# A change to a kernel

A Trainium2 kernel in raw Bass. Each change is traced through the code before it is run; then its result is given, and at the end why.

## The inputs

The reference program's inputs, by name, type and shape:

~~~text
x: float32 [16, 64, 256]
ctx_1024: float32 [16, 1601, 256]
L0_xattn_Wq: float32 [256, 256]
L0_xattn_bq: float32 [256]
L0_xattn_Wk: float32 [256, 256]
L0_xattn_bk: float32 [256]
L0_xattn_Wv: float32 [256, 256]
L0_xattn_bv: float32 [256]
L0_xattn_Wo: float32 [256, 256]
L0_xattn_bo: float32 [256]
L0_xattn_w1: float32 [64, 3]
L0_xattn_b1: float32 [64]
L0_xattn_w2: float32 [64, 64]
L0_xattn_b2: float32 [64]
L0_xattn_w3: float32 [1, 64]
L0_xattn_b3: float32 [1]
L0_attn_ln_g: float32 [256]
L0_attn_ln_b: float32 [256]
L0_attn_mix_w: float32 [256, 1, 3]
L0_attn_mix_b: float32 [256]
L0_attn_Wi: float32 [256, 256]
L0_attn_bi: float32 [256]
L0_attn_Wsin: float32 [256, 64]
L0_attn_bsin: float32 [64]
L0_attn_Wd: float32 [256, 64]
L0_attn_bd: float32 [64]
L0_attn_Wsel: float32 [256, 64]
L0_attn_bsel: float32 [64]
L0_attn_Wso: float32 [64, 256]
L0_attn_bso: float32 [256]
L0_attn_Wg: float32 [256, 256]
L0_attn_bg: float32 [256]
L0_attn_Wout: float32 [256, 256]
L0_attn_bout: float32 [256]
L0_ffn_w_gate: float32 [704, 256]
L0_ffn_w_up: float32 [704, 256]
L0_ffn_w_down: float32 [256, 704]
~~~

## The kernel

This version passes the check below. Parts that the changes do not touch are left out, as marked.

~~~python
from contextlib import ExitStack
import concourse.bass as bass
from concourse import mybir
ALU = mybir.AluOpType
ACT = mybir.ActivationFunctionType
AX = mybir.AxisListType
F32 = mybir.dt.float32
F32R = mybir.dt.float32r
I32 = mybir.dt.int32
P = 128
B = 16
SQ = 64
D = 256
DB = D // P
NTOK = B * SQ
TILES = NTOK // P
H = 16
HD = D // H
SK = 1601
NPAIR = H // 2
PPB = NPAIR // DB
QT4 = H // 4
RT = P // PPB
CH = [(0, 400), (400, 400), (800, 400), (1200, 401)]
NCH = len(CH)
CW = max(w for _, w in CH)
KTILES = (SK + P - 1) // P
KLAST = SK - (KTILES - 1) * P
GW = 4 * P
S1U = NCH * NPAIR
VU = (KTILES + 1) // 2
S2U = VU * PPB
DH = 64
SD = 64
FF = 704
FT = (FF + P - 1) // P
FLAST = FF - (FT - 1) * P
FC = FF // 2
QB = 16
EPS = 1e-5
NPR = 5
VR = D + D // 2
NKF = 2
LOG_T_MAX = 2.302585092994046
LOG_T_MIN = -LOG_T_MAX
STEPS = S1U
HALF = P // 2
def before(u):
    return (u - 3, 0) if u >= 3 else ((S1U - 3, S1U - 2, S1U - 1)[(u + 1) % 3], 1)
PJ_PLAN = [(2, ("k", 4, 0)), (5, ("v", 4, 0)), (7, ("k", 5, 0)), (9, ("v", 5, 0)), (10, ("m",)), (12, ("k", 6, 0)),
           (14, ("v", 6, 0)), (17, ("k", 0, 1)), (19, ("v", 0, 1)), (21, ("k", 1, 1)), (23, ("v", 1, 1)),
           (25, ("k", 2, 1)), (27, ("v", 2, 1)), (29, ("k", 3, 1)), (31, ("v", 3, 1))]
N_M = sum(w[0] == "m" for _, w in PJ_PLAN)
N_OLD = sum(w[0] != "m" and w[-1] == 0 for _, w in PJ_PLAN)
N_NEW = len(PJ_PLAN) - N_M - N_OLD
CTX_AT = {3: (5, 0), 7: (6, 0), 10: (0, 1), 15: (1, 1), 20: (2, 1), 24: (3, 1), 28: (4, 1)}
UNTIL = [(lo + w - 1) // (2 * P) for lo, w in CH]
S2_AT = [14 + v for v in range(S2U)]
STATS_AT = [1, 3, 7, 9]
MLP_AT = {4: 0, 5: 1, 6: 2}
N_MLP = len(MLP_AT)
W_AT, GELU_AT, C_AT = 2, 5, 8
FIN_AT = [12, 13]
COL = {}
for _n, _w in [("bq", 2), ("bk", 2), ("bv", 2), ("b1", 1), ("b2", 1), ("b3", 1), ("ln_g", 2), ("ln_b", 2),
               ("mix_w", 6), ("mix_b", 2), ("bi", 2), ("bsin", 1), ("bd", 1), ("bsel", 1), ("bso", 2), ("bg", 2)]:
    COL[_n] = sum(w for _, w in COL.values()), _w
NCOL = sum(w for _, w in COL.values())
NCST = 4
QN = 10
WQ_CALLS = 6
WT_USES = 9
TL_USES = 15
NCONST, NLATE = 11 + 2 + 16, 8
SC_DIFF, SC_SUMS, SC_VAR, SC_CLIP, SC_N = 2, 5, 15, 16, 22
FIN_PV, FIN_N = 4, 8
SETUP_HALVES = 6
SETUP_MV = SETUP_LN = SETUP_HALVES + 2 * TILES
WQ_SLOT = {0: {6: 0, 12: 1, 18: 2, 24: 3}, 1: {10: 4, 16: 5}}
W_SLOT = {1: {12: 0, 14: 1, 16: 2, 18: 3, 21: 4, 24: 5}, 2: {12: 6, 14: 7, 16: 8}}
T_AT = {"wo": 15, "h_t": 21, "state": 24, "u": 26, "g": 28, "y": 30, "out": 32, "x_t": 41, "gate0": 43, "up0": 46,
        "gate1": 48, "up1": 51, "h_t0": 58, "h_t1": 60, "down": 62}
LN_AT = [17, 19, 34]
QUANT_AT = {LN_AT[2] + 1: (0, range(0, 3)), LN_AT[2] + 2: (0, range(3, 7)), LN_AT[2] + 3: (0, range(7, 10)),
            **{T_AT["up1"] + 2 + i: (1, range(2 * i, 2 * i + 2)) for i in range(5)}}
TD_STEPS = ["x1a", "x1", "bn2", "ag2", "xin", "bn3", "base", "ag3", "h0", "c1g0", "c1g1", "c2g0", "c2g1", "c3g0",
            "c3g1", "dec", "dec2", "drive", "selh", "zero", "scan", "ss", "gg", "y0", "y1", "zm", "zt", "x2a", "x2",
            "bn4", "ag4", "xn4", "gate0", "up0", "gate1", "up1", "outs"]
TD = {n: i for i, n in enumerate(TD_STEPS)}
TD_N = len(TD_STEPS)
TA_STEPS = ["ht0", "ht1", "xst", "dec", "sel", "u0", "u1", "g0", "g1", "xq", "th0", "th1", "hq0", "hq1"]
TA = {n: i for i, n in enumerate(TA_STEPS)}
TA_N = len(TA_STEPS)
class Slot:
    def __init__(self, it, r, b=None):
        self.it, self.r, self.b = it, r, b
        self.first = 1 if b is None else 0
        self.par = r % 2
        self.tail = b is None or b >= 3
    def lin(self, k, c=0):
        return self.it * (2 * k) + (2 * k * self.first + k * self.r + c)
    def tile(self, k, c=0):
        return self.it * k + (c - k + k * self.first)
    def prev(self):
        if self.b is None:
            return Slot(self.it, self.r - 1)
        return Slot((self.b - 2) // 2, 1 + (self.b - 2) % 2, self.b - 1)
    def unit(self, step, lag):
        return (self, step - lag) if step >= lag else (self.prev(), STEPS + step - lag)
    def second(self, step, lag):
        at, s = (step - lag, self)
        if at < S2_AT[0]:
            at, s = STEPS + at, self.prev()
        return s, (S2_AT.index(at) if at in S2_AT else S2U)
    def td(self, name):
        return self.tile(TD_N, 1 if name is None else TD[name] + 2)
    def ta(self, name):
        return self.tile(TA_N, TA[name] + 1)
    def tl(self, use):
        return self.tile(TL_USES, use + 1)
    def qc(self, call):
        return self.tile(2 * QN, QN * (WQ_CALLS + call + 1))
    def q32(self, off):
        return self.it * 128 + 128 * ((self.r + off) // 2 + 1 + self.first)
    def loads(self, w, off):
        return self.it * (16 * VU) + 16 * (VU * self.first + (VU * (self.r + off) + w) // 2 + 1)
    def context_at(self, step):
        return step in CTX_AT and self.has(*((-1, B - 2) if CTX_AT[step][1] else (0, B - 1)))
    def place(self, w, off):
        return (self.par + off + w) % NKF
    def has(self, lo, hi):
        return self.b is None or lo <= self.b <= hi
    def pj(self, n):
        if self.b is None:
            return self.lin(N_M + N_OLD + N_NEW, N_NEW + N_OLD + N_NEW - (N_M + N_OLD + N_NEW) + n)
        full = N_M + N_OLD + N_NEW
        if self.b == -1:
            return n
        if self.b == 0:
            return N_NEW + n
        if self.b <= B - 1:
            return N_NEW + N_OLD + N_NEW + full * (self.b - 1) + n
        return N_NEW + N_OLD + N_NEW + full * (B - 2) + N_M + N_OLD + n
    def after(self, what):
        return next(use + 1 for _, use, w in self.plan() if w == what)
    def plan(self):
        got = []
        for step, what in PJ_PLAN:
            if what[0] == "m":
                ok = self.has(1, B)
            elif what[-1] == 0:
                ok = self.has(0, B - 1)
            else:
                ok = self.has(-1, B - 2)
            if ok:
                got.append((step, self.pj(len(got)), what))
        return got
def need(eng, sem, value):
    if isinstance(value, int) and value <= 0:
        return
    eng.wait_ge(sem, value)
def run(eng, slot):
    for b in (-1, 0, 1, 2):
        slot(Slot((b - 1) // 2, 1 + (b - 1) % 2, b))
    with eng.bass.Fori(0, B // 2 - 2, engines=(eng.engine,), hint_back_edge=True) as it:
        slot(Slot(it, 1))
        slot(Slot(it, 2))
    for b in range(B - 1, B + 3):
        slot(Slot((b - 1) // 2, 1 + (b - 1) % 2, b))
def build(nc, t, q_dram, out):
    ctx = ExitStack()
    with ctx:
        def sb(name, shape, dt=F32):
            return ctx.enter_context(nc.sbuf_tensor(name, shape, dt))
        def ps(name):
            return ctx.enter_context(nc.psum_tensor(name, [P, 512], F32))
        def sem(name):
            return ctx.enter_context(nc.semaphore(name))
# ... lines 179 to 202 left out
        cr = sb("cr", [P, NKF, 2, DB, 2 * P], F32R)
        kt = [sb(f"kt{i}", [P, DB, SK + 1]) for i in range(2)]
        vt = [sb(f"vt{i}", [P, KTILES * VR]) for i in range(2)]
        xs = xn = vt[0][:, 0:TILES * D].rearrange("p (a b) -> p a b", b=D)
        xnt = vt[1][:, 0:TILES * D].rearrange("p (g n) -> p g n", g=DB)
        def vblocks(i):
            return vt[i][:, :].rearrange("p (k n) -> p k n", n=3 * HD)
        def vhead(i, k, m, g, r, j):
            at = VR * k + 3 * HD * (4 * g + 2 * (r // 2) + j) + HD * (r % 2)
            return vt[i][0:m, at:at + 2 * HD]
        qbd = [sb(f"qbd{i}", [P, DB, P]) for i in range(2)]
        q2bd = sb("q2bd", [P, DB, P])
        sx = sb("sx", [P, DB, P])
        shrow = sb("shrow", [P, DB, P], F32R)
        ones_r = sb("ones_r", [P, P], F32R)
        ering = sb("ering", [P, 3, CW])
        pring = sb("pring", [P, NPR, GW])
# ... lines 220 to 242 left out
        def part(n):
            taken[0] += n
            return late[:, taken[0] - n:taken[0]]
        xt, x1, xin, h0, x2 = (part(D) for _ in range(5))
        xn4, outs = xin, h0
        mixt, ut, gt, zt, xqt = (part(DB * P).rearrange("p (a b) -> p a b", b=P) for _ in range(5))
        rows = part(2 * D).rearrange("p (a b) -> p a b", b=D)
        ht = part(DB * 2 * (SQ + 2)).rearrange("p (g b n) -> p g b n", g=DB, b=2)
        th = part(FC)
        hb = part(FF)
        qa = sb("qa", [P, 3 * D])
        hqt = qa[:, :].rearrange("p (a b) -> p a b", b=P)
        qm = sb("qm", [P, 3 * D])
        sdt = qm[0:SD, :].rearrange("p (a b) -> p a b", b=P)
        qs = sb("qs", [P, 3, 3 * D // QB])
        s1p = [ps(f"s1p{i}") for i in range(3)]
        s2p = [ps(f"s2p{i}") for i in range(2)]
        pvp = ps("pvp")
        pjp = ps("pjp")
        tlp = ps("tlp")
        consts_in = sem("consts_in")
        late_in = sem("late_in")
        xt_in = sem("xt_in")
        ctx_in = [sem(f"ctx_in{i}") for i in range(NKF)]
        ctx_hi, ctx_lo = sem("ctx_hi"), sem("ctx_lo")
        q_out = sem("q_out")
        q_in = [sem(f"q_in{i}") for i in range(2)]
        q_zero = sem("q_zero")
        ht_zero = sem("ht_zero")
        setup = sem("setup")
        setup_act = sem("setup_act")
        setup_pool = sem("setup_pool")
        setup_pe = sem("setup_pe")
        s1_full, s1_max, s1_exp, s1_sum = (sem(n) for n in ("s1_full", "s1_max", "s1_exp", "s1_sum"))
        pj_full, pj_free = sem("pj_full"), sem("pj_free")
        ks_ready = sem("ks_ready")
        mlp_full, mlp_free = sem("mlp_full"), sem("mlp_free")
        sc = sem("sc")
        w_ready, c_ready = (sem(n) for n in ("w_ready", "c_ready"))
        s2_full, s2_exp, pv_done = (sem(n) for n in ("s2_full", "s2_exp", "pv_done"))
        vt_ones = sem("vt_ones")
        fin_c = sem("fin_c")
        qc = sem("qc")
        tl_full = sem("tl_full")
        wt_full, wt_out = sem("wt_full"), sem("wt_out")
        td = sem("td")
        tg = sem("tg")
        ta = sem("ta")
        out_done = sem("out_done")
        def col(name, k=0, n=P):
            return cols[0:n, COL[name][0] + k:COL[name][0] + k + 1]
        block = ctx.enter_context(nc.Block())
        def span(start, size):
            return slice(start, start + size) if isinstance(start, int) else bass.ds(start, size)
        @block.sync
        def _(sp):
            def rowblocks(name):
                return t[name].rearrange("(c p) n -> p c n", p=P)
            sp.dma_start(xs[:, :, :], rowblocks("x")).then_inc(consts_in, 16)
            for w, n in ((wq, "wq"), (wk, "wk"), (wv, "wv")):
                sp.dma_start(w[:, :, :], rowblocks(n)).then_inc(consts_in, 16)
            for w, n in ((ident, "ident"), (blockmask, "blockmask"), (cols, "cols"),
                         (w2s, "w2"), (w3b, "w3b")):
                sp.dma_start(w[:, :], t[n]).then_inc(consts_in, 16)
            sp.dma_start(w1b[:, :, :], t["w1b"]).then_inc(consts_in, 16)
            sp.dma_start(cst[:, :], t["cst"][:, 0:NCST]).then_inc(consts_in, 16)
            head = t["cst"][:, NCST:NCST + QT4 * H].rearrange("p (g i h) -> p g i h", g=DB, i=2)
            for i in range(2):
                half = slice(HALF * i, HALF * i + HALF)
                sp.dma_start(hmask[half, :, :], head[half, :, i, :]).then_inc(consts_in, 16)
            order = t["wo"].rearrange("(g n a i e) d -> g i a e n d", g=DB, n=2, a=2, i=2)
            bias = t["cols"].rearrange("(n a i e) m -> i a e n m", n=2, a=2, i=2)
            for q in range(8):
                g, i, a = q // 4, q // 2 % 2, q % 2
                rows_ = slice(HD * q, HD * q + HD)
                lo = COL["bv"][0]
                sp.dma_start(wo[rows_, :, :], order[g, i, a, :, :, :]).then_inc(consts_in, 16)
                sp.dma_start(bvs[rows_, :, :], bias[i, a, :, :, lo:lo + DB]).then_inc(consts_in, 16)
            def load_context(w, place, batch):
                lo = 2 * P * w
                n = min(2 * P, SK - lo)
                sp.dma_start(stage[:, place, :, 0:n], t["ctx"][batch, :, lo:lo + n]
                             .rearrange("a (c p) k -> p (a c) k", p=P)).then_inc(ctx_in[place], 16)
            for w in range(NKF):
                load_context(w, w, slice(0, 1))
            sp.wait_ge(setup_act, 8)
            sp.dma_start(q_dram.rearrange("(g p) n -> p g n", p=P), qt).then_inc(q_out, 16)
            sp.wait_ge(q_out, 16)
            def load_queries(par, start):
                src = q_dram[:, span(start, SQ)].rearrange("(g r d) n -> r d g n", g=DB, d=HD)
                for r in range(2 * PPB):
                    i = r % 2
                    sp.dma_start(qbd[par][HD * r:HD * r + HD, :, SQ * i:SQ * i + SQ], src[r, :, :, :]
                                 ).then_inc(q_in[par], 16)
            sp.wait_ge(q_zero, 1)
            load_queries(0, 0)
            def slot(s):
                if s.tail and s.r == 1:
                    need(sp, wt_out, WT_USES)
                    need(sp, td, s.td(None))
                    sp.dma_start(xt[:, :], t["x"][span(s.tile(P), P), :]).then_inc(xt_in, 16)
                for w in range(VU):
                    if s.b is None or -1 <= s.b <= B - 2:
                        if w == 1 and s.has(0, B - 2):
                            if s.has(1, B):
                                need(sp, sc, s.lin(SC_N, 0))
                            load_queries(1 - s.par, s.lin(SQ, SQ))
                        if s.b != -1 or w >= NKF:
                            need(sp, ctx_lo, s.lin(VU, VU + w - 1))
                            load_context(w, s.place(w, 1), span(s.lin(1, 1), 1))
                    if w == VU - 2 and s.tail and s.r == 2:
                        need(sp, td, s.td("outs"))
                        sp.dma_start(out[span(s.tile(P), P), :], outs[:, :]).then_inc(out_done, 16)
# ... lines 356 to 362 left out
                if s.b == 2:
                    sp.wait_ge(wt_out, WT_USES)
                    sp.dma_start(rows[:, :, :], t["rows"]).then_inc(out_done, 16)
            run(sp, slot)
            sp.wait_ge(out_done, 16 * TILES + 16)
        @block.tensor
        def _(pe):
            pe.wait_ge(consts_in, 16 * NCONST)
            banks = [s1p[0], s1p[1], s1p[2], s2p[0]]
            for k in range(4):
                g, half = k % 2, k // 2
                pe.wait_ge(setup, SETUP_LN + 4 * (half + 1))
                for j in range(4):
                    mm = nc.tensor.transpose(banks[k][:, P * j:P * j + P], xn[:, 4 * half + j, P * g:P * g + P],
                                             ident[:, :])
                mm.then_inc(setup_pe, 1)
            for k in range(4):
                g, half = k % 2, k // 2
                pe.wait_ge(setup_act, 4)
                for d in range(DB):
                    mm = nc.tensor.matmul(banks[k][:, :], wq[:, d, P * g:P * g + P],
                                          xnt[:, d, 512 * half:512 * half + 512], start=(d == 0), stop=(d == DB - 1))
                mm.then_inc(setup_pe, 1)
            pe.wait_ge(setup_act, 8)
            pe.wait_ge(setup, SETUP_LN + TILES + 4)
            def project(s, use, what):
                need(pe, pj_free, use)
                if what[0] == "m":
                    need(pe, sc, s.lin(SC_N, 0))
                    for g in range(DB):
                        mm = nc.tensor.matmul(pjp[:, P * g:P * g + P], sx[:, g, :], ident[:, :], start=True, stop=True)
                    mm.then_inc(pj_full, 1)
                    return
# ... lines 396 to 399 left out
                if what[0] == "k":
                    n = 2 * P if w < VU - 1 else KLAST + KLAST % 2
                    for g in range(DB):
                        for cp, wp, d in parts:
                            mm = nc.tensor.matmul(pjp[:, 2 * P * g:2 * P * g + n], wkv[:, 0, wp, d, P * g:P * g + P],
                                                  c[:, cp, d, 0:n], start=(cp + wp + d == 0),
                                                  stop=((cp, d) == (1, 1)))
                else:
                    for j in range(min(2, KTILES - 2 * w)):
                        m = P if 2 * w + j < KTILES - 1 else KLAST
                        for cp, wp, d in parts:
                            mm = nc.tensor.matmul(pjp[0:m, D * j:D * j + D], c[:, cp, d, P * j:P * j + m],
                                                  wkv[:, 1, wp, d, :], start=(cp + wp + d == 0),
                                                  stop=((cp, d) == (1, 1)))
                mm.then_inc(pj_full, 1)
            def temperature(s, n):
                need(pe, mlp_free, s.lin(N_MLP, n - N_MLP))
                if n == 0:
                    need(pe, sc, s.lin(SC_N, SC_VAR - SC_N))
                    if s.tail:
                        need(pe, td, s.td(None if s.r == 1 else "x2a"))
                    if s.has(3, 3):
                        pe.wait_ge(wt_out, WT_USES)
                    if s.b == 2:
                        pe.wait_ge(wt_out, len(W_SLOT[1]))
                    for f in range(3):
                        mm = nc.tensor.matmul(tlp[0:DH, 0:H], w1m[:, f, :], fm[:, f, :, :].rearrange("p i h -> p (i h)"),
                                              start=(f == 0), stop=(f == 2))
                elif n == 1:
                    mm = nc.tensor.matmul(tlp[:, 0:H], w2s[:, :], hid[:, 0, :], start=True, stop=True)
                else:
                    mm = nc.tensor.matmul(tlp[:, 0:H], w3b[:, :], hid[:, 1, :], start=True, stop=True)
                mm.then_inc(mlp_full, 1)
            def scores(s, u):
                c, p = u // NPAIR, u % NPAIR
                g, r = p // PPB, p % PPB
                lo, w = CH[c]
                if u == 0:
                    need(pe, q_in[s.par], s.q32(0))
                if u == (NCH - 1) * NPAIR:
                    need(pe, ks_ready, s.lin(1, 1))
                was, back = before(u)
                need(pe, s1_exp, s.lin(S1U, was + 1 - S1U * back))
                w += c == NCH - 1
                rows = slice(RT * r, RT * r + RT)
                nc.tensor.matmul(s1p[u % 3][:, 0:w], qbd[s.par][rows, g, :], kt[s.par][rows, g, lo:lo + w],
                                 start=True, stop=True).then_inc(s1_full, 1)
            def unit2(v):
                k = 2 * (v // PPB)
                return k, (S2_AT[v] + 2) % PPB, [min(P, SK - P * (k + i)) for i in range(min(2, KTILES - k))]
            def scores2(s, units):
                for v in units:
                    k, r, ms = unit2(v)
                    rows = slice(RT * r, RT * r + RT)
                    if v == 0:
                        need(pe, pj_free, s.after(("m",)))
                    need(pe, s2_exp, s.lin(S2U, v - 1 - S2U))
                    n = len(ms)
                    nc.tensor.matmul(s2p[v % 2][0:ms[0], 0:DB * P * n], ones_r[rows, 0:ms[0]],
                                     shrow[rows, :, :].unsqueeze(1).to_broadcast([RT, n, DB, P]),
                                     start=True, stop=False, skip_group_check=True)
                for i in range(len(unit2(units[0])[2])):
                    for g in range(DB):
                        for v in units:
                            k, r, ms = unit2(v)
                            rows = slice(RT * r, RT * r + RT)
                            lo = P * (k + i)
                            at = P * (DB * i + g)
                            mm = nc.tensor.matmul(s2p[v % 2][0:ms[i], at:at + P],
                                                  kt[1 - s.par][rows, g, lo:lo + ms[i]], q2bd[rows, g, :],
                                                  start=False, stop=True, skip_group_check=True)
                            if i == len(ms) - 1 and g == DB - 1:
                                mm.then_inc(s2_full, 1)
            def values(s, v):
                k, r, ms = unit2(v)
                if v == 0:
                    need(pe, vt_ones, 2)
                    need(pe, fin_c, s.lin(FIN_N, FIN_PV - 2 * FIN_N))
                need(pe, s2_exp, s.lin(S2U, v + 1 - S2U))
                for i in range(len(ms)):
                    for g in range(DB):
                        for j in range(2):
                            q = 2 * g + j
                            at = P * (DB * i + g) + SQ * j
                            mm = nc.tensor.matmul(pvp[32 * q:32 * q + 32, SQ * r:SQ * r + SQ],
                                                  vhead(1 - s.par, k + i, ms[i], g, r, j),
                                                  pring[0:ms[i], v % NPR, at:at + SQ],
                                                  start=(v == 0 and i == 0), stop=(k + i == KTILES - 1),
                                                  skip_group_check=True)
                mm.then_inc(pv_done, 1)
            def weights(s, use):
                pe.wait_ge(mlp_free, s.lin(N_MLP, 0))
                if use == 0:
                    pe.wait_ge(late_in, 16 * NLATE)
                if use < 6:
                    raw = (gate_raw, up_raw)[use // 3]
                    pe.wait_ge(qc, QN * (2 * (use // 3) + (1 if use % 3 == 0 else 2)))
                    need(pe, wt_out, use)
                    k = use % 3
                    for d in range(DB):
                        for j in range(2):
                            mm = nc.tensor.transpose(tlp[:, 2 * P * d + P * j:2 * P * d + P * j + P],
                                                     raw[:, 2 * k + j, P * d:P * d + P], ident[:, :])
                else:
# ... lines 504 to 506 left out
                    for j in range(2):
                        m = min(P, FF - P * (2 * k + j))
                        for d in range(DB):
                            mm = nc.tensor.transpose(tlp[0:m, D * j + P * d:D * j + P * d + P],
                                                     down_raw[:, d, P * (2 * k + j):P * (2 * k + j) + m], ident[:, :])
                mm.then_inc(wt_full, 1)
            def tail(s, pos):
                def blocks(w, rhs):
                    for g in range(DB):
                        for d in range(DB):
                            last = nc.tensor.matmul(tlp[:, P * g:P * g + P], w[:, d, P * g:P * g + P], rhs[:, d, :],
                                                    start=(d == 0), stop=(d == DB - 1))
                    return last
                if pos == T_AT["wo"]:
                    need(pe, fin_c, s.lin(FIN_N, -FIN_N))
                    pe.wait_ge(wt_out, WT_USES)
                    need(pe, td, s.td(None))
                    if s.has(1, B):
                        need(pe, mlp_free, s.lin(N_MLP, 0))
                    for g in range(DB):
                        mm = nc.tensor.matmul(tlp[:, 0:D], attnt[:, g, :], wo[:, g, :], start=(g == 0),
                                              stop=(g == DB - 1))
                elif pos == T_AT["h_t"]:
                    need(pe, td, s.td("h0"))
                    for g in range(DB):
                        mm = nc.tensor.transpose(tlp[:, P * g:P * g + P], h0[:, P * g:P * g + P], ident[:, :])
                elif pos == T_AT["state"]:
                    need(pe, td, s.td("c3g1"))
                    need(pe, ta, s.ta("ht1"))
                    for k in range(3):
                        for d in range(DB):
                            mm = nc.tensor.matmul(tlp[0:SD, P * k:P * k + P], wst[:, k, d, :], mixt[:, d, :],
                                                  start=(d == 0), stop=(d == DB - 1))
                elif pos == T_AT["u"]:
# ... lines 541 to 545 left out
                elif pos == T_AT["y"]:
                    need(pe, ta, s.ta("g1"))
                    need(pe, td, s.td("ss"))
                    for g in range(DB):
                        mm = nc.tensor.matmul(tlp[:, P * g:P * g + P], wso[:, P * g:P * g + P], sdt[:, 5, :],
                                              start=True, stop=True)
                elif pos == T_AT["out"]:
                    need(pe, td, s.td("zt"))
                    for g in range(DB):
                        mm = nc.tensor.matmul(tlp[:, 0:D], zt[:, g, :], wout[:, g, :], start=(g == 0),
                                              stop=(g == DB - 1))
                elif pos == T_AT["x_t"]:
                    need(pe, qc, s.qc(0))
                    if s.has(1, B):
                        need(pe, mlp_free, s.lin(N_MLP, 0))
                    for g in range(DB):
                        mm = nc.tensor.transpose(tlp[:, P * g:P * g + P], xn4[:, P * g:P * g + P], ident[:, :])
                elif pos in (T_AT["gate0"], T_AT["gate1"]):
                    c = 0 if pos == T_AT["gate0"] else 1
                    if c == 0:
                        need(pe, ta, s.ta("xq"))
                    else:
                        need(pe, td, s.td("up0"))
                    for d in range(DB):
                        mm = nc.tensor.matmul(tlp[:, 0:FC], xqt[:, d, :], gate_t[:, d, FC * c:FC * c + FC],
                                              start=(d == 0), stop=(d == DB - 1))
                elif pos in (T_AT["up0"], T_AT["up1"]):
                    c = 0 if pos == T_AT["up0"] else 1
                    need(pe, td, s.td(("gate0", "gate1")[c]))
                    for d in range(DB):
                        mm = nc.tensor.matmul(tlp[:, 0:FC], xqt[:, d, :], up_t[:, d, FC * c:FC * c + FC],
                                              start=(d == 0), stop=(d == DB - 1))
                elif pos in (T_AT["h_t0"], T_AT["h_t1"]):
                    c = 0 if pos == T_AT["h_t0"] else 1
                    if c == 0:
                        need(pe, qc, s.qc(1))
                    else:
                        need(pe, ta, s.ta("hq0"))
                    for j in range(4 if c == 0 else 2):
                        k = 4 * c + j
                        m = P if k < FT - 1 else FLAST
                        mm = nc.tensor.transpose(tlp[0:m, P * j:P * j + P], hb[:, P * k:P * k + m], ident[:, :])
                elif pos == T_AT["down"]:
                    need(pe, ta, s.ta("hq1"))
                    for k in range(FT):
                        m = P if k < FT - 1 else FLAST
                        mm = nc.tensor.matmul(tlp[:, 0:D], hqt[0:m, k, :], down_t[0:m, k, :], start=(k == 0),
                                              stop=(k == FT - 1))
                else:
                    return
                mm.then_inc(tl_full, 1)
            def slot(s):
                plan = {step: (use, what) for step, use, what in s.plan()}
                for step in range(STEPS):
                    if step % 2 == 0:
                        if s.has(0, B - 1):
                            scores(s, step)
                            scores(s, step + 1)
                        s_, v = s.second(step, 0)
                        if s_.has(1, B) and v < S2U:
                            scores2(s_, (v, v + 1))
                        if step in MLP_AT and s.has(1, B):
                            temperature(s, MLP_AT[step])
                        s_, v = s.second(step, 2)
                        if s_.has(1, B) and v < S2U:
                            values(s_, v)
                            values(s_, v + 1)
                    if step in plan:
                        project(s, *plan[step])
                    if step % 2 == 1 and step in MLP_AT and s.has(1, B):
                        temperature(s, MLP_AT[step])
                    if s.b in W_SLOT and step in W_SLOT[s.b]:
                        weights(s, W_SLOT[s.b][step])
                    if s.tail:
                        tail(s, step + STEPS * (s.r - 1))
            run(pe, slot)
        @block.scalar
        def _(act):
            banks = [s1p[0], s1p[1], s1p[2], s2p[0]]
            for k in range(4):
                g, half = k % 2, k // 2
                act.wait_ge(setup_pe, k + 1)
                nc.scalar.activation(xnt[:, g, 512 * half:512 * half + 512], banks[k][:, :],
                                     ACT.Identity).then_inc(setup_act, 1)
            act.wait_ge(setup, SETUP_HALVES)
            for k in range(4):
                g, half = k % 2, k // 2
                act.wait_ge(setup_pe, 4 + k + 1)
                nc.scalar.activation(qt[:, g, 512 * half:512 * half + 512], banks[k][:, :], ACT.Identity,
                                     bias=halves[:, 4 + g:5 + g], scale=0.25).then_inc(setup_act, 1)
            def project(s, use, what):
                if what[0] == "v":
                    return
                need(act, pj_full, use + 1)
                if what[0] == "m":
                    nc.scalar.activation(shrow[:, :, :].rearrange("p a b -> p (a b)"), pjp[:, 0:DB * P],
                                         ACT.Identity).then_inc(pj_free, 1)
                    return
                _, w, off = what
                m = 2 * P if w < VU - 1 else KLAST
                if w == 0:
                    need(act, ks_ready, s.lin(1, 1))
                lo = 2 * P * w
                for g in range(DB):
                    mm = nc.scalar.activation(kt[(s.par + off) % 2][:, g, lo:lo + m], pjp[:, 2 * P * g:2 * P * g + m],
                                              ACT.Identity, bias=col("bk", g), accum_out=ksum[:, g, w:w + 1])
                mm.then_inc(pj_free, 1)
            def gelu(s, n):
                need(act, mlp_full, s.lin(N_MLP, n + 1 - N_MLP))
                nc.scalar.activation(hid[:, n, :], tlp[0:DH, 0:H], ACT.Gelu,
                                     bias=col("b1" if n == 0 else "b2", 0, DH)).then_inc(mlp_free, 1)
            def split_context(s, w, off):
                need(act, ctx_in[s.place(w, off)], s.loads(w, off))
                if w < NKF:
                    need(act, pj_full, s.after(("v", VU + w - NKF, 0)) if s.has(0, B) else 0)
                elif ("v", w - NKF, off) in [what for _, _, what in s.plan()]:
                    need(act, pj_full, s.after(("v", w - NKF, off)))
                else:
                    need(act, pj_full, s.prev().after(("v", w - NKF, 1)))
                nc.scalar.activation(cr[:, s.place(w, off), 0, :, :], stage[:, s.place(w, off), :, :],
                                     ACT.Identity).then_inc(ctx_hi, 1)
            def exp1(s, u):
                c, p = u // NPAIR, u % NPAIR
                w = CH[c][1]
                need(act, s1_max, s.lin(S1U, u + 1))
                was, back = before(u)
                need(act, s1_sum, s.lin(S1U, was + 1 - S1U * back))
                nc.scalar.activation(ering[:, u % 3, 0:w], s1p[u % 3][:, 0:w], ACT.Exp,
                                     bias=negm[s.par][:, p, c:c + 1]).then_inc(s1_exp, 1)
            def exp2(s, v):
                k = v // PPB
                m, n = (P, GW) if k < VU - 1 else (KLAST, GW // 2)
                need(act, s2_full, s.lin(S2U, v + 1 - S2U))
                last = v - NPR if v >= NPR else S2U - 1 - (S2U - 1 - v) % NPR - S2U
                need(act, pv_done, s.lin(S2U, last + 1 - S2U))
                nc.scalar.activation(pring[0:m, v % NPR, 0:n], s2p[v % 2][0:m, 0:n], ACT.Exp).then_inc(s2_exp, 1)
            def weights(use):
                act.wait_ge(wt_full, use + 1)
                if use < 6:
                    dst = (gate_t, up_t)[use // 3]
                    lo = 2 * P * (use % 3)
                    w = min(2 * P, FF - lo)
                    nc.scalar.activation(dst[:, :, lo:lo + w],
                                         tlp[:, :].rearrange("p (d n) -> p d n", d=DB)[:, :, 0:w],
                                         ACT.Identity).then_inc(wt_out, 1)
# ... lines 691 to 737 left out
            def slot(s):
                plan = {step: (use, what) for step, use, what in s.plan()}
                for step in range(STEPS):
                    if s.has(1, B) and step == W_AT:
                        need(act, sc, s.lin(SC_N, SC_DIFF - SC_N))
                        nc.scalar.activation(st[:, 1, :, :], st[:, 0, :, :], ACT.Exp).then_inc(w_ready, 1)
                    if s.has(1, B) and step == GELU_AT + 1:
                        gelu(s, 1)
                    if s.has(1, B) and step == C_AT:
                        need(act, sc, s.lin(SC_N, SC_CLIP - SC_N))
                        nc.scalar.activation(lt[:, 2, :], lt[:, 1, :], ACT.Exp, scale=-1.0).then_inc(c_ready, 1)
                    s_, v = s.second(step, 1)
                    if s_.has(1, B) and v < S2U:
                        exp2(s_, v)
                    s_, u = s.unit(step, 1)
                    if s_.has(0, B - 1):
                        exp1(s_, u)
                    s_, at = s.unit(step, 1)
                    uses = {step_: (use, what) for step_, use, what in s_.plan() if what[0] in ("k", "m")}
                    if at in uses:
                        project(s_, *uses[at])
                    if s.context_at(step):
                        split_context(s, *CTX_AT[step])
                    if s.b in W_SLOT and step - 1 in W_SLOT[s.b]:
                        weights(W_SLOT[s.b][step - 1])
                    if s.tail:
                        tail(s, step + STEPS * (s.r - 1))
                    if s.has(1, B) and step == GELU_AT:
                        gelu(s, 0)
            run(act, slot)
        @block.gpsimd
        def _(pool):
# ... lines 770 to 776 left out
            def slot(s):
                for step in range(STEPS):
# ... lines 779 to 785 left out
                    if s.tail and pos in LN_AT:
# ... lines 787 to 790 left out
                        need(pool, tg, s.tile(6, 2 * n + 1))
# ... lines 792 to 795 left out
        def _(dve):
            class Chain:
                def __init__(self, sem_, base):
                    self.sem, self.base, self.n = sem_, base, 0
                def __call__(self, ins, wait=True):
                    ins.then_inc(self.sem, 1)
                    self.n += 1
                    if wait:
                        dve.wait_ge(self.sem, self.base + self.n)
# ... lines 805 to 807 left out
            for i in range(2):
                zero = nc.vector.memset(qbd[i][:, :, :], 0.0)
            zero.then_inc(q_zero, 1)
            dve.wait_ge(consts_in, 16 * NCONST)
            c(nc.vector.tensor_scalar(ones_r[:, :], ident[:, :], 0.0, 1.0, ALU.mult, ALU.add), False)
            c(nc.vector.tensor_scalar(halves[:, 0:2], cols[:, COL["bd"][0]:COL["bd"][0] + 2], 0.5, None, ALU.mult), False)
            c(nc.vector.tensor_scalar(halves[:, 2:4], cols[:, COL["bg"][0]:COL["bg"][0] + 2], 0.5, None, ALU.mult), False)
            c(nc.vector.tensor_scalar(halves[:, 4:6], cols[:, COL["bq"][0]:COL["bq"][0] + 2], 0.25, None, ALU.mult), False)
            for g in range(DB):
                half = slice(HALF * g, HALF * g + HALF)
                c(nc.vector.tensor_copy(bvp[half, :], bvs[half, :, g]), False)
            assert c.n == SETUP_HALVES
# ... lines 820 to 838 left out
            def quantize(v, nb, idx, ops=range(QN)):
# ... lines 840 to 843 left out
                def wide(x):
                    return x.unsqueeze(2).to_broadcast([P, nb, QB])
                for op in ops:
                    if op > 0:
                        dve.wait_ge(qc, idx + op)
                    if op == 0:
                        ins = nc.vector.tensor_reduce(am, v, AX.X, ALU.max, apply_absolute_value=True)
                    elif op == 1:
                        ins = nc.vector.tensor_scalar(scale, am, 1.0 / 6.0, 1e-12, ALU.mult, ALU.max)
# ... lines 853 to 870 left out
            def blocks16(v):
                return v.rearrange("p (a b) -> p a b", b=QB)
            def weights(call):
                if call == 0:
                    dve.wait_ge(late_in, 16 * NLATE)
                else:
                    dve.wait_ge(qc, QN * call)
                if call < 4:
                    raw = (gate_raw, up_raw)[call // 2]
                    k = 3 * (call % 2)
                    v = raw[:, k:k + 3, :].rearrange("p a b -> p (a b)")
                else:
                    v = down_raw[:, call - 4, :]
                quantize(blocks16(v), v.shape[1] // QB, QN * call)
            def maxima(s, u):
                ch, p = u // NPAIR, u % NPAIR
                w = CH[ch][1]
                need(dve, s1_full, s.lin(S1U, u + 1))
                if ch == NCH - 1:
                    nc.vector.tensor_copy(feat[s.par][:, 0, p:p + 1], s1p[u % 3][:, w:w + 1])
                nc.vector.tensor_reduce(negm[s.par][:, p, ch:ch + 1], s1p[u % 3][:, 0:w], AX.X, ALU.max,
                                        negate=True).then_inc(s1_max, 1)
            def sums(s, u):
                ch, p = u // NPAIR, u % NPAIR
                need(dve, s1_exp, s.lin(S1U, u + 1))
                nc.vector.bn_stats(est[:, p, ch, :], ering[:, u % 3, 0:CH[ch][1]]).then_inc(s1_sum, 1)
            def statistics(s, part):
                par = 1 - s.par
                f, nm = feat[par], negm[par]
                count, mean, dev = (est[:, :, :, k::3] for k in range(3))
                def wide(x):
                    return x.unsqueeze(2).to_broadcast([P, NPAIR, NCH])
                def twice(x):
                    return x.unsqueeze(3).to_broadcast([P, NPAIR, NCH, 2])
# ... lines 905 to 942 left out
                elif part == 3:
# ... lines 944 to 953 left out
                    c(nc.vector.scalar_tensor_tensor(
                        out=sx[:, :, 0::RT], in0=f[:, 1, :].rearrange("p (g r) -> p g r", g=DB), scalar=2.0,
                        in1=r8[:, 1, :].rearrange("p (g r) -> p g r", g=DB), op0=ALU.mult, op1=ALU.mult), False)
                    need(dve, s2_full, s.lin(S2U, -S2U))
                    c(nc.vector.scalar_tensor_tensor(out=q2bd[:, :, :], in0=qbd[par][:, :, :], scalar=2.0,
                                                     in1=ccol[:, :].unsqueeze(2).to_broadcast([P, DB, P]),
                                                     op0=ALU.mult, op1=ALU.mult), False)
                    assert SC_CLIP + c.n == SC_N
            def project(s, use, what):
                if what[0] == "v":
                    _, w, off = what
                    need(dve, pj_full, use + 1)
                    n = PPB * min(2, KTILES - 2 * w)
                    m = P if w < VU - 1 else KLAST
                    nc.vector.tensor_copy(
                        vblocks((s.par + off) % 2)[0:m, 4 * PPB * w:4 * PPB * w + 2 * n, :]
                        .rearrange("p (k i) (a e) -> p k i a e", i=2, a=3)[:, :, :, 0::2, :],
                        pjp[0:m, 0:n * 4 * HD].rearrange("p (k a i e) -> p k i a e", a=2, i=2, e=HD)
                        ).then_inc(pj_free, 1)
                elif what[0:2] == ("k", VU - 1):
                    need(dve, pj_free, use + 1)
                    nc.vector.tensor_reduce(kt[(s.par + what[-1]) % 2][:, :, SK], ksum[:, :, :], AX.X,
                                            ALU.add).then_inc(ks_ready, 1)
            def finish(s, part):
                if part == 1:
                    return divide(s)
                c = Chain(fin_c, s.lin(FIN_N, -2 * FIN_N))
                pv = pvp[:, 0:2 * P].rearrange("p (g i q) -> p g i q", g=DB, i=2)
                need(dve, pv_done, s.lin(S2U, -S2U))
                c(nc.vector.tensor_scalar(fin[:, 0, :, :], pv[:, :, 1, :], cst[:, 2:3], None, ALU.mult), False)
                c(nc.vector.tensor_scalar(fin[:, 1, :, :], pv[:, :, 0, :], cst[:, 2:3], None, ALU.mult))
# ... lines 985 to 989 left out
            def divide(s):
                c = Chain(fin_c, s.lin(FIN_N, FIN_PV - 2 * FIN_N))
                c(nc.vector.stream_shuffle(fin[:, 2, :, :], fin[:, 0, :, :], [(r + HD) % 32 for r in range(32)]))
                c(nc.vector.reciprocal(fin[:, 2, :, :], fin[:, 2, :, :]))
                c(nc.vector.tensor_tensor(fin[:, 1, :, :], fin[:, 1, :, :], fin[:, 2, :, :], ALU.mult))
                bv = bvp[:, :].unsqueeze(2).to_broadcast([P, DB, SQ])
                c(nc.vector.tensor_tensor(attnt[:, :, SQ * s.par:SQ * s.par + SQ], fin[:, 1, :, :], bv, ALU.add), False)
                assert FIN_PV + c.n == FIN_N
            def tail(s, pos):
                def chain(first):
                    return Chain(td, s.tile(TD_N, TD[first] + 1))
                if pos == T_AT["wo"] + 1:
                    need(dve, tl_full, s.tl(0))
                    need(dve, xt_in, s.tile(16, 16))
                    need(dve, out_done, s.tile(16, 16))
                    c = chain("x1a")
                    c(nc.vector.tensor_tensor(x1[:, :], tlp[:, 0:D], xt[:, :], ALU.add))
                    c(nc.vector.tensor_tensor(x1[:, :], x1[:, :], rows[:, 0, :], ALU.add))
                    c(nc.vector.bn_stats(bns[:, 0, :], x1[:, :]))
                    nc.vector.memset(idle[:, :], 0.0)
                    c(nc.vector.bn_aggr(mv[:, 0, :], bns[:, 0, :]), False)
                elif pos == LN_AT[0] + 1:
                    need(dve, tg, s.tile(6, 2))
# ... lines 1013 to 1018 left out
                elif pos == LN_AT[1] + 1:
                    need(dve, tg, s.tile(6, 4))
# ... lines 1021 to 1073 left out
                elif pos == LN_AT[2] + 1:
                    need(dve, tg, s.tile(6, 6))
# ... lines 1076 to 1095 left out
                if pos in QUANT_AT:
# ... lines 1097 to 1100 left out
                    quantize(blocks16(v[:, :]), v.shape[1] // QB, s.tile(2 * QN, QN * (WQ_CALLS + call)), ops)
# ... lines 1102 to 1133 left out
def kernel(**inputs):
# ... lines 1135 to 1139 left out
    t = {n: nc.dram_tensor(f"in_{n}", a.shape, mybir.dt.from_np(a.dtype), kind="ExternalInput").ap()
         for n, a in arrays.items()}
    q_dram = nc.dram_tensor("q_dram", (D, NTOK), F32, kind="Internal").ap()
    out = nc.dram_tensor("out_y", (NTOK, D), F32, kind="ExternalOutput").ap()
# ... lines 1144 to 1149 left out
    def c(a):
        return np.ascontiguousarray(a)
    def column(a):
        a = a.reshape(-1)
        if a.size == 1:
            return np.broadcast_to(a.reshape(1, 1), (P, 1))
        if a.size < P:
            return np.concatenate([a, np.zeros(P - a.size, a.dtype)]).reshape(P, 1)
        return a.reshape(-1, P).T
# ... lines 1159 to 1189 left out
~~~

## The check

Each version is built for the chip and then run in the instruction-level simulator with its race detector on. The run must end, and the outputs must be finite and agree with the reference within bounds. A version can fail by a data race, a semaphore race, a deadlock, NaN or inf, wrong values, a read of memory that it has not written, or a refusal by the build. The simulator fills memory that was never written with NaN and refuses most reads of bytes that still belong to an earlier tile.

## Change 1, to the kernel above

~~~diff
--- before.py
+++ after.py
@@ -61,6 +61,7 @@
 N_MLP = len(MLP_AT)
 W_AT, GELU_AT, C_AT = 2, 5, 8
 FIN_AT = [12, 13]
+FILL_AT, FILL_ROWS_AT, N_FILL = (2, 4), (10, 12), 8
 COL = {}
 for _n, _w in [("bq", 2), ("bk", 2), ("bv", 2), ("b1", 1), ("b2", 1), ("b3", 1), ("ln_g", 2), ("ln_b", 2),
                ("mix_w", 6), ("mix_b", 2), ("bi", 2), ("bsin", 1), ("bd", 1), ("bsel", 1), ("bso", 2), ("bg", 2)]:
@@ -447,9 +448,24 @@
             def unit2(v):
                 k = 2 * (v // PPB)
                 return k, (S2_AT[v] + 2) % PPB, [min(P, SK - P * (k + i)) for i in range(min(2, KTILES - k))]
-            def scores2(s, units):
+            def fill():
+                for _ in range(N_FILL):
+                    nc.tensor.matmul(pvp[:, DB * P:2 * DB * P], ones_r[:, :], shrow[:, :, :], start=False, stop=True,
+                                     skip_group_check=True)
+            def fill_rows(s, u):
+                if u == FILL_ROWS_AT[-1]:
+                    need(pe, s2_exp, s.lin(S2U, 0))
+                for i in range(2):
+                    r = (u + 2 + i) % PPB
+                    rows = slice(RT * r, RT * r + RT)
+                    dst = s2p[i][:, 0:DB * P] if u == FILL_ROWS_AT[-1] else pvp[:, DB * P:2 * DB * P]
+                    nc.tensor.matmul(dst, qbd[s.par][rows, 0, :], kt[s.par][rows, 0, 0:DB * P],
+                                     start=u == FILL_ROWS_AT[-1], stop=True, skip_group_check=True)
+            def scores2(s, units, fills=False):
                 for v in units:
                     k, r, ms = unit2(v)
+                    if fills and v % 2 == 1:
+                        fill()
                     rows = slice(RT * r, RT * r + RT)
                     if v == 0:
                         need(pe, pj_free, s.after(("m",)))
@@ -601,9 +617,11 @@
                         if s.has(0, B - 1):
                             scores(s, step)
                             scores(s, step + 1)
+                            if step in FILL_ROWS_AT and s.has(2, B - 1):
+                                fill_rows(s, step)
                         s_, v = s.second(step, 0)
                         if s_.has(1, B) and v < S2U:
-                            scores2(s_, (v, v + 1))
+                            scores2(s_, (v, v + 1), step in FILL_AT)
                         if step in MLP_AT and s.has(1, B):
                             temperature(s, MLP_AT[step])
                         s_, v = s.second(step, 2)
~~~

### Trace

1. Hunks in order.
 - Constants `FILL_AT=(2,4)`, `FILL_ROWS_AT=(10,12)`, `N_FILL=8`.
 - `fill()`: 8 matmuls `ones_r` x `shrow` into `pvp[:, 256:512]`, `start=False`.
 - `fill_rows(s,u)`: two 32-row matmuls of `qbd[s.par]` x `kt[s.par]`. They go into `pvp[:, 256:512]` at u=10, and into `s2p[0]`, `s2p[1]` columns 0:256 at u=12, behind a new wait on `s2_exp`.
 - `scores2` gains `fills`, with `fill()` before each odd v.
 - PE slot: `fill_rows` at steps 10 and 12 if `s.has(2, B - 1)`; `scores2(..., step in FILL_AT)`.

2. Constants. SK=1601 gives KTILES=13, KLAST=65 and VU=7. NPAIR=8 and DB=2 give PPB=4, RT=32, S2U=28, and `S2_AT` is 14..41. STEPS = S1U = 32.

3. Operands of `fill`. `ones_r` [128,128] and `shrow` [128,2,128] are both F32R in SBUF, and the output is 128 x 256 fp32 in one bank. The existing `scores2` already pairs a multi-dimensional `shrow` view with a flat PSUM output. `fill_rows` uses the same tensors and row slices as `scores`: K=32, M=128, N=256. Legal.

4. Does `fill` disturb the sums in `pvp`? `values` writes `SQ * r:SQ * r + SQ` with r in 0..3, so columns 0:256, and `finish` reads `pvp[:, 0:2 * P]`. Columns 256:512 are disjoint. The accumulate bits are cleared bank-wide per quadrant only by `start=(v == 0 and i == 0)`. The fill has `start=False`, so it clears nothing. This matches what the Trainium skill's PSUM page says of `first_mm`: it clears bits for the whole bank in the written quadrants, while a write without it leaves others' bits alone.

5. When do fills run? At slot b step 2, `second(2,0)` gives at=34, prev, v=20, so the pair is (20,21) with a fill before 21. At step 4 the pair is (22,23) with a fill before 23. The v=0 start came at step 16 of slot b-1, so the first fill overwrites columns 256:512 and the later ones add. Is anything unwritten read? Under v=0, PE waited `pj_free` at `s.after(("m",))`, whose increment is ACT's write of `shrow`. `ones_r` is written by DVE in setup and already feeds `scores2`. Closed.

6. Does a later `shrow` write meet these reads? ACT's "m" copy waits `pj_full` from the PE matmuls at step 10, issued after steps 2 and 4. The TensorE page says matmuls complete in program order, so the reads are over.

7. Could DVE's `finish` be reading the `pvp` bank during a fill? `finish` waits `pv_done` at `s.lin(S2U, -S2U)`, all 28 units of the previous slot. At steps 2, 4 and 10 PE has not yet issued values 26 and 27 (`second(10,2)`: at=40, v=26), which come after `fill_rows` at step 10. The finish before that is covered by PE's `fin_c` wait under v=0: `divide` does not read `pvp`, and `FIN_PV` bounds the `pvp` reading part. No engine-to-engine overlap on that bank from these sites.

8. `fill_rows` at u=10. `(u + 2 + i) % PPB` gives r=0 and r=1, while scores 10 and 11 use r=2 and 3. Both fills write `pvp[:, 256:512]` from row tiles 0 and 1, with no wait between. The Trainium skill's PSUM page states that two TensorE writes from different row tiles into one bank and quadrant can collide. That is a real hazard on silicon. Whether the simulator's detector compares two instructions of one in-order queue is not shown. The passing lines put adjacent row tiles into different banks (`s1p[u % 3]`, `s2p[v % 2]`), so they give no evidence either way. The data are in columns nobody reads. This stays open as a possible B.

9. Reads at u=10 and 12: `kt[s.par][rows, 0, 0:256]`. Context blocks written with offset 0 in this slot are w=4,5,6, columns from 1024; blocks 0..3 with offset 1 go to the other parity. `load_queries` targets `1 - s.par`. Columns 0:256 were already read by chunk 0 scores in this slot. Closed.

10. The new wait: `need(pe, s2_exp, s.lin(S2U, 0))` at u=12. What does it ask? `lin(k, c)` for a peeled slot has first=0. For b=2: it=(2-1)//2=0 and r=1+1%2=2, so the value is 0+0+28*2+0 = 56.

11. How many `s2_exp` increments can exist there? Only `exp2` increments it, once per (slot, v), for `s_.has(1, B)`. Slots -1 and 0 give none. Slot 1 owns 28 units: its first, v=0, is issued by PE at step 14 of slot 1, and v=26,27 at step 8 of slot 2 (at=40). Numbering check with `values`: slot 1, v=0 waits `lin(28, 1-28)` = 28-27 = 1, and v=27 waits 28. So slot 1 fills counts 1..28 and slot 2 fills 29..56.

12. Slot 2's own units begin at its step 14: `second(14,0)` returns (self, 0). At step 12, `second(12,0)` has at=12 below 14, so at=44 of prev, which is not in `S2_AT`. So at step 12 of slot 2, PE has issued exactly 28 units, and `s2_exp` can reach at most 28.

13. Can ACT advance without PE? `exp2(s_, v)` for slot 2, v=0 waits `need(act, s2_full, s.lin(S2U, v + 1 - S2U))` = 29. `s2_full` is incremented only by PE in `scores2`, and the 29th comes from step 14, behind the blocked wait. PE waits for 56 while ACT's `exp2` for slot 2 needs `s2_full` 29. The cycle closes; no other engine increments either semaphore in the printed lines.

14. Is the wait really reached? `s.has(2, B - 1)` is true for b=2, step 12 is in `FILL_ROWS_AT`, and u equals `FILL_ROWS_AT[-1]`. `need` drops only non-positive ints, and 56 is not one. The neighbouring convention confirms the count: `finish` and `statistics` in the same slot use `s.lin(S2U, -S2U)` = 28 for "previous slot complete". The new line asks for one whole slot more.

15. Other effects at u=12: `start=True` on `s2p` clears bits, but the next unit there also starts with `start=True`. Later slots would need 28b against 28(b-1), the same gap, but slot 2 never gets past it.

16. Ranking. The wait for 56 with at most 28 reachable is certain on every schedule, in slot 2 step 12. The two row tiles into one bank at step 10 come slightly earlier, but count only if the detector treats same-queue matmuls as conflicting. Forecast: the kernel builds, runs through slots -1, 0 and 1, and stops in slot 2 with PE on `s2_exp` and ACT on `s2_full`.

Verdict before the run: it deadlocks (chance of passing: 3 in 100).

### Result

The version failed with a data race.

~~~text
PsumBankConflict: PSUM bank conflict (core 0): PE WRITE(pvp) and the earlier PE WRITE(pvp) both use PSUM bank 5, partitions 0-31, and nothing orders them: the earlier instruction is PE instruction #953 and engine PE is only synchronized with PE instructions through #929. PSUM collision: two Tensor Engine matmuls from different row tiles (stationary operands at SBUF partitions 0 and 32, tiling mode 32x128) write the same PSUM bank quadrant (partitions 0-127 and 0-127) without ordering. The PE array runs different row tiles of one tiling mode concurrently; on trn2 this is NRT error 1004 (PSUM_COLLISION) at 4 or more fp32 columns per matmul and silently wrong sums at 1-2 columns.
Prior Instruction I-1631 :  PE Matmult out=[dt.float32@pvp_set+256:[[512, 128], [1, 256]]] in=[dt.float32@kt0_set:[[3204, 32], [1, 256]], dt.float32@qbd0_set:[[256, 32], [1, 128]]] start_tensor_calc=False stop_tensor_calc=True tile_size=(32, 128) tile_position=(0, 0) 
Current Instruction I-1632 :  PE Matmult out=[dt.float32@pvp_set+256:[[512, 128], [1, 256]]] in=[dt.float32@kt0_set+102528:[[3204, 32], [1, 256]], dt.float32@qbd0_set+8192:[[256, 32], [1, 128]]] start_tensor_calc=False stop_tensor_calc=True tile_size=(32, 128) tile_position=(32, 0) 
  Fil
~~~

## Trying a fix

Step 8 found it: I-1631 and I-1632 are `fill_rows` at u=10, r=0 and 1, both into `pvp`. One row tile must serve both. Steps 10-13 give the wait to mend. The u=12 fills also need ordering before units 0 and 1 at step 14.

~~~diff
--- before.py
+++ after.py
@@ -455,7 +455,7 @@
             def fill_rows(s, u):
                 if u == FILL_ROWS_AT[-1]:
-                    need(pe, s2_exp, s.lin(S2U, 0))
+                    need(pe, s2_exp, s.lin(S2U, -S2U))
                 for i in range(2):
-                    r = (u + 2 + i) % PPB
+                    r = (u + 2 + (i if u == FILL_ROWS_AT[-1] else 0)) % PPB
                     rows = slice(RT * r, RT * r + RT)
                     dst = s2p[i][:, 0:DB * P] if u == FILL_ROWS_AT[-1] else pvp[:, DB * P:2 * DB * P]
@@ -616,8 +616,8 @@
                     if step % 2 == 0:
                         if s.has(0, B - 1):
+                            if step in FILL_ROWS_AT and s.has(2, B - 1):
+                                fill_rows(s, step)
                             scores(s, step)
                             scores(s, step + 1)
-                            if step in FILL_ROWS_AT and s.has(2, B - 1):
-                                fill_rows(s, step)
                         s_, v = s.second(step, 0)
                         if s_.has(1, B) and v < S2U:
~~~

Both `pvp` fills now use row tile 0 in queue order. The wait asks 28 in slot 2, which is reachable. Fills now precede `scores(12)`, so the `s1_exp` wait of `scores(15)` orders them before units 0 and 1, which reuse `s2p` from other row tiles. The earlier wait adds no cycle: `scores(12)` already needs ACT past `exp2(27)`. What remains is a conflict with the `values` matmuls, which run in another tiling mode. Chance of passing: 88 in 100.

The patched version passed the check.

The run confirms that the three edits pass together. It reported no conflict between the fills and the `values` matmuls. One row tile was not the only cure for the pair: two banks, or a wait between the two writes, would also meet the rule. It does not test the wait for 28 or the earlier place of `fill_rows` alone, and the patched version was not run on a chip.

The patch cures the pair and adds no semaphore. It gives up row tile 1 at u=10: both fills there now use row tile 0, so they no longer occupy two row tiles. The fills now stand before both `scores` calls.

## Why change 1 failed

The Trainium skill's PSUM page decides the case: different row tiles may not write one bank quadrant at the same time, and software must order them. Program order on PE is not enough. Before the change, neighbouring row tiles went to different banks, and reuse of a bank stood behind `s1_exp` or `s2_exp`.

A chip is harmed too: 256 fp32 columns is above the 4 at which error 1004 is reported.

The trace in hindsight. Step 8 left its finding open because the detector's treatment of one in-order queue "is not shown", and step 16 ranked the later deadlock above it, so its forecast was wrong. Being in one queue is no exemption under the PSUM page's rule, and the slot reaches u=10 before u=12. In-order completion, used correctly in step 6, does not stop the two from overlapping.

Step 15 is incomplete. It looked at the `s2p` fills only for the bits that `start=True` clears. At u=12 the rows are (14) % 4 = 2 and (15) % 4 = 3, while v=0 and v=1 use (16) % 4 = 0 and (17) % 4 = 1 on the same banks. As the change stood, no wait that PE makes between those fills and v=0 counts an increment that comes after them: `scores(15)` waits for the exp of unit 12, whose matmul stood before the fills. The patched version gets that order from the `s1_exp` wait of `scores(15)`, because unit 12 now comes after the fills.

The arithmetic of steps 10 to 14 recounts correctly: 56 wanted, 28 reachable. That deadlock was not run, because the conflict stopped the run first; the patched version asks for 28.

To carry over. When an added matmul uses fewer than 128 contraction rows, list the row tile of every neighbouring write to its PSUM bank quadrant. Where two different row tiles of one tiling mode write the same bank quadrant, use one row tile or two banks, or put an explicit PE drain between the two writes, or make PE wait, before the second write, for an increment that comes after the first has completed. The one PE queue does not give that order.
